# A change to a kernel

A Trainium2 kernel in raw Bass. Each change is traced through the code before it is run; then its result is given, and at the end why.

## The inputs

From the reference program:

~~~python
kernel_name = 'mk_vit_tower_d2_tok_img512_r4_68f498'
~~~

The reference program's inputs, by name, type and shape:

~~~text
x: float32 [64, 3, 64, 64]
L0_tok_W: float32 [128, 768]
L0_tok_b: float32 [128]
L0_attn_W_in: float32 [512, 128]
L0_attn_b_in: float32 [512]
L0_attn_W_out: float32 [128, 256]
L0_attn_b_out: float32 [128]
L0_ffn_Wg: float32 [128, 8]
L0_ffn_W1: float32 [8, 128, 128]
L0_ffn_b1: float32 [8, 128]
L0_ffn_W2: float32 [8, 128, 128]
L0_ffn_b2: float32 [8, 128]
L0_ffn_gamma: float32 [8, 128]
L0_ffn_beta: float32 [8, 128]
L1_attn_Wq: float32 [8, 128, 128]
L1_attn_bq: float32 [8, 128]
L1_attn_Wk: float32 [8, 128, 128]
L1_attn_bk: float32 [8, 128]
L1_attn_Wv: float32 [8, 128, 128]
L1_attn_bv: float32 [8, 128]
L1_attn_Wo: float32 [1024, 128]
L1_ffn_gate_w: float32 [8, 128]
L1_ffn_biases: float32 [8]
L1_ffn_w1: float32 [8, 128, 256]
L1_ffn_w3: float32 [8, 128, 256]
L1_ffn_w2: float32 [8, 256, 128]
L1_ffn_sw1: float32 [128, 256]
L1_ffn_sw3: float32 [128, 256]
L1_ffn_sw2: float32 [256, 128]
~~~

## The kernel

This version passes the check below. Parts that the changes do not touch are left out, as marked.

~~~python
import math
import concourse.bass as bass
from concourse import mybir
from contextlib import ExitStack
ALU = mybir.AluOpType
ACT = mybir.ActivationFunctionType
AX = mybir.AxisListType
F32 = mybir.dt.float32
F32R = mybir.dt.float32r
BF16 = mybir.dt.bfloat16
U32 = mybir.dt.uint32
I32 = mybir.dt.int32
P = 128
D = 128
TOK = 1024
NT = TOK // P
HALVES = 2
HT = NT // HALVES
HC = HT * P
SEQ = 16
KC = 6
HG = 2
E0 = 8
E1 = 9
NH = 8
# ... lines 26 to 31 left out
def build(nc, t, out):
    with ExitStack() as ctx:
        def sb(name, shape, dt=F32):
            return ctx.enter_context(nc.sbuf_tensor(name, shape, dt))
        def sem(name):
            return ctx.enter_context(nc.semaphore(name))
        bank = [ctx.enter_context(nc.psum_tensor(f"bank{i}", [P, 512], F32)) for i in range(8)]
        x_in = sb("x_in", [P, NT, KC, P])
        x_place = x_in[:, :, :, :].rearrange("p i c k -> p (i c k)")
# ... lines 41 to 45 left out
        att_b = smalls[:, 4:4 + 3 * NH].rearrange("p (a n) -> p a n", n=NH)
# ... lines 47 to 54 stand in the diff
        m0_gamma = sb("m0_gamma", [P, E0, D])
# ... lines 56 to 59 left out
        ones = sb("ones", [P, P])
# ... lines 61 to 72 left out
        gru_bn = sb("gru_bn", [P, HG])
        gru_bh = sb("gru_bh", [P, HG])
        GH = sb("GH", [P, NH, D], F32R)
        GL = sb("GL", [P, NH, D], F32R)
        U = sb("U", [P, NH, D])
        bqk = sb("bqk", [P, NH])
        att_small = sb("att_small", [P, 3 * NH])
        att_ob = sb("att_ob", [P, D])
        w1H = sb("w1H", [P, E0, P], F32R)
        w1L = sb("w1L", [P, E0, P], F32R)
        w2_mean = sb("w2_mean", [P, E0])
        w2c = sb("w2c", [P, E0, D])
# ... lines 85 to 91 left out
        w13 += [w[:, :].rearrange("p (a c) n -> p a c n", a=2) for w in (w1H, w1L, GH, GL)]
# ... lines 93 to 95 left out
        hb = sb("hb", [P, NT, D])
        stats = sb("stats", [P, NT, 6])
        mv = sb("mv", [P, NT, 2])
        ve = sb("ve", [P, NT])
        rstd = sb("rstd", [P, NT])
        nmean = sb("nmean", [P, NT])
        shift = sb("shift", [P, NT])
        xn = sb("xn", [P, HALVES, HT, D])
# ... lines 104 to 106 left out
        gru = sb("gru", [P, 4 * HG, HC])
        gf = gru[:, 0:HG]
# ... lines 109 to 115 stand in the diff
        score_q = sb("score_q", [P, 2, 2 * NH, BLK])
# ... lines 117 to 127 left out
        comb1 = sb("comb1", [P, E1, NT])
# ... lines 129 to 135 stand in the diff
        coef = sb("coef", [P, 2, HT])
# ... lines 137 to 142 left out
        smalls_ld = sem("smalls_ld")
# ... lines 144 to 146 left out
        att_vo_ld = sem("att_vo_ld")
# ... lines 148 to 153 left out
        gru_hb = sem("gru_hb")
# ... lines 155 to 158 left out
        act_step = sem("act_step")
        tok_mm = sem("tok_mm")
        tok_ev = sem("tok_ev")
# ... lines 162 to 164 left out
        xn_rdy = sem("xn_rdy")
# ... lines 166 to 169 left out
        gru_split = sem("gru_split")
# ... lines 171 to 176 stand in the diff
        der_mm = sem("der_mm")
        der_hi = sem("der_hi")
        der_lo = sem("der_lo")
        small_mm = sem("small_mm")
        small_ev = sem("small_ev")
        bqk_rdy = sem("bqk_rdy")
        b2_parts = sem("b2_parts")
        b2x_rdy = sem("b2x_rdy")
        w2c_rdy = sem("w2c_rdy")
# ... lines 186 to 199 left out
        cf_rdy = sem("cf_rdy")
# ... lines 201 to 207 stand in the diff
        q_mm = sem("q_mm")
# ... lines 209 to 218 left out
        av_mm = sem("av_mm")
        av_hb = sem("av_hb")
        av_ev = sem("av_ev")
# ... lines 222 to 233 left out
        def half(a, hf):
            return a[:, hf * HT:(hf + 1) * HT]
        def cols(hf):
# ... lines 237 to 246 stand in the diff
            if u == U1 - 1 and i >= 2:
# ... lines 248 to 250 left out
        def _(sp):
            sp.dma_start(tok_w[:], t["tok_w"]).then_inc(tok_ld, 16)
            for i in range(NT):
                if i >= AHEAD:
                    sp.wait_ge(x_ld[i - AHEAD], 16)
# ... lines 256 to 258 left out
            sp.wait_ge(x_ld[NT - AHEAD], 16)
            sp.dma_start(m0_w1[:], t["m0_w1"]).then_inc(w1_ld, 16)
            sp.wait_ge(x_ld[NT - 2], 16)
            for dst, name in ((wqT, "wqT"), (wkT, "wkT")):
                sp.dma_start(dst, t[name]).then_inc(att_qk_ld, 16)
            sp.dma_start(gru_wo[:], t["gru_wo"]).then_inc(gru_o_ld, 16)
            sp.dma_start(m0_w2[:], t["m0_w2"]).then_inc(w2_ld, 16)
            for dst, name in ((wvT, "wvT"), (wo, "wo")):
                sp.dma_start(dst, t[name]).then_inc(att_vo_ld, 16)
            sp.dma_start(m0_gamma[:], t["m0_gamma"].unsqueeze(0).broadcast_to([P, E0, D])).then_inc(gamma_ld, 16)
# ... lines 269 to 281 left out
        def _(g):
            steps = [0]
            def step(ins):
                steps[0] += 1
                ins.then_inc(pool_step, 1)
                g.wait_ge(pool_step, steps[0])
# ... lines 288 to 301 left out
            first, second = slice(0, SEQ), slice(SEQ, BLK)
# ... lines 303 to 307 left out
            def root(n, hf):
                g.wait_ge(ln_var, n + 1)
                g.tensor_tensor(half(rstd, hf), half(ve, hf), expo[:], ALU.pow).then_inc(ln_rstd, 1)
                if n in ON_ACT:
                    g.wait_ge(ln_rstd, n + 1)
                    g.tensor_tensor(half(shift, hf), half(nmean, hf), half(rstd, hf), ALU.mult).then_inc(ln_shift, 1)
            g.wait_ge(smalls_ld, 16)
            g.tensor_tensor(bqk[:], att_b[:, 0], att_b[:, 1], ALU.mult).then_inc(bqk_rdy, 1)
            g.wait_ge(gru_w_ld, 16)
            step(g.tensor_tensor(gruH[:], gru_w[:], zero[:].broadcast_to([P, 4 * P]), ALU.add))
            g.tensor_tensor(gruL[:], gru_w[:], gruH[:].bitcast(F32), ALU.subtract).then_inc(gru_split, 1)
            def split_w1(e):
                g.wait_ge(w1_ld, 16)
# ... lines 321 to 329 stand in the diff
                g.tensor_tensor(half(gw2, hf)[:, :, 2 - count:2],
                                base_e[:, 0:HT * count].rearrange("p (i k) -> p i k", k=count), tiles,
# ... lines 332 to 356 stand in the diff
                g.wait_ge(u_rdy, u + 1)
# ... lines 358 to 380 stand in the diff
                g.wait_ge(m1_ld, 16 * 2)
                if e in (4, 5):
                    g.wait_ge(h_mm, U0)
                if e in (6, 7):
                    g.wait_ge(q_mm, HALVES * NH)
                g.tensor_tensor(high, m1_w13[:, e], zero[:].unsqueeze(2).broadcast_to([P, 4, P]),
                                ALU.add).then_inc(w13_high, 1)
                g.wait_ge(w13_high, e + 1)
                g.tensor_tensor(low, m1_w13[:, e], high.bitcast(F32), ALU.subtract).then_inc(w13_rdy, 1)
            def att_bias(hf):
                g.wait_ge(small_ev, 2)
                g.tensor_tensor(half(hb, hf), half(h, hf), att_ob[:].unsqueeze(1).broadcast_to([P, HT, D]),
                                ALU.add).then_inc(av_hb, 1)
            g.wait_ge(xn_rdy, 6)
# ... lines 395 to 398 left out
            root(6, 0)
# ... lines 400 to 403 left out
        def _(act):
            act.dma_start(rows[:], t["rows"].unsqueeze(0).broadcast_to([P, 2 * D + E0])).then_inc(rows_ld, 16)
            act.dma_start(smalls[:], t["smalls"]).then_inc(smalls_ld, 16)
# ... lines 407 to 410 left out
            def high_part(n, hf):
                act.wait_ge(xt_mm, n + 1)
                act.activation(xH[:, cols(hf)], bank[7][:], ACT.Copy).then_inc(xh_rdy, 1)
            def normalise(n, hf):
                act.wait_ge(ln_shift, ON_ACT.index(n) + 1)
                if n >= 2:
                    act.wait_ge(xt_mm, n - 1)
                for i in range(HT):
                    ti = hf * HT + i
                    ins = act.activation(xn[:, hf, i], h[:, ti], ACT.Identity, bias=shift[:, ti:ti + 1],
                                         scale=rstd[:, ti:ti + 1])
                ins.then_inc(xn_rdy, 1)
            def whole(n, hf):
                act.wait_ge(xl_rdy, n + 1)
                act.activation(xT[:, cols(hf)], bank[7][:], ACT.Copy).then_inc(xt_rdy, 1)
            def gru_sigmoids(hf, c):
                act.wait_ge(gru_mm, HG * hf + c + 1)
                if hf:
                    act.wait_ge(gru_scan, c + 1)
# ... lines 430 to 469 stand in the diff
                if u >= 2:
                    act.wait_ge(y_mm, u - 1)
                act.activation(hid0[:, u % 2], bank[4 + u % 2][:], ACT.Relu,
                               bias=m0_b1[:, u % E0:u % E0 + 1]).then_inc(hid_rdy, 1)
            def square(u):
                act.wait_ge(y_mm, u + 1)
                if u:
                    act.wait_ge(ss_rdy, u)
                for i in range(HT):
                    ins = act.activation(sqy[:, i], y0(u)[:, i * D:(i + 1) * D], ACT.Square,
                                         accum_out=ss[:, u % 4, i:i + 1])
                ins.then_inc(ss_rdy, 1)
            def deviation(u):
                act.wait_ge(ss_rdy, u + 1)
                if u >= 4:
# ... lines 485 to 519 stand in the diff
                act.wait_ge(q_mm, NH * hf + i + 1)
                if i == 0 and hf:
                    act.wait_ge(s_mm, 2)
                act.activation(qT[:, i], bank[Q_BANKS[(NH * hf + i) % 3]][:], ACT.Identity,
                               bias=att_small[:, i:i + 1]).then_inc(q_ev, 1)
# ... lines 525 to 527 left out
            def z_out(hf, tp):
                for j in range(4):
                    n = 4 * (2 * hf + tp) + j
                    act.wait_ge(z_mm, n + 1)
# ... lines 532 to 538 stand in the diff
            high_part(5, 1)
# ... lines 540 to 568 left out
        def _(pe):
# ... lines 570 to 573 left out
            def transposes(n, hf):
                pe.wait_ge(xn_rdy, n + 1)
# ... lines 576 to 586 left out
            def tokens(i):
                pe.wait_ge(x_ld[i], 16)
                if i >= 2:
                    pe.wait_ge(tok_ev, i - 1)
# ... lines 591 to 594 left out
            def gru_in(hf):
                x_ready(hf)
                for c in range(HG):
                    if hf:
                        pe.wait_ge(gru_sig, c + 1)
                        pe.wait_ge(gru_cand, c + 1)
# ... lines 601 to 604 left out
            def gru_project(hf):
                pe.wait_ge(gru_scan, HG * (hf + 1))
                pe.wait_ge(gru_o_ld, 16)
                for i in range(HT):
                    dst = bank[7 if hf else 4][:]
                    for c in range(HG):
                        ins = pe.matmul(dst[:, i * D:(i + 1) * D], gh[hf][:, c, i * P:(i + 1) * P], gru_wo[:, c],
# ... lines 612 to 623 stand in the diff
                tokens(i)
            transposes(0, 0)
            tokens(NT - 2)
            pe.wait_ge(gru_split, 1)
# ... lines 628 to 651 stand in the diff
                    ins = pe.matmul(bank[6 if n == 2 else 7][:, i * E0:(i + 1) * E0], xT[:, i * P:(i + 1) * P], weights,
# ... lines 653 to 659 left out
                three(bank[4 + u % 2][:], w1H[:, e], w1L[:, e], xH[:, cols(hf)], xL[:, cols(hf)]).then_inc(h_mm, 1)
# ... lines 661 to 673 stand in the diff
                    ins = pe.matmul(y0(u)[:, i * D:(i + 1) * D], hid0[:, u % 2, i * P:(i + 1) * P], w2c[:, e],
                                    start=False, stop=i == HT - 1, skip_group_check=True)
                ins.then_inc(y_mm, 1)
# ... lines 677 to 683 stand in the diff
                    ins = pe.matmul(bank[6][0:E0, i * P:(i + 1) * P], comb0[:, :, hf * HT + i], ident[:],
                                    start=True, stop=True)
                ins.then_inc(gT_mm, 1)
            def betas(hf):
                pe.wait_ge(gT_ev, hf + 1)
                pe.wait_ge(beta_ld, 16)
                for i in range(HT):
                    ins = pe.matmul(bank[6][:, i * D:(i + 1) * D], gT[:, hf, i * P:(i + 1) * P], m0_beta[:],
                                    start=True, stop=True)
                ins.then_inc(beta_mm, 1)
# ... lines 694 to 705 stand in the diff
            for u in range(U0):
                w2_product(u)
                if u + 2 < U0:
# ... lines 709 to 711 left out
                if u == 1:
                    pe.wait_ge(xt_rdy, 1)
# ... lines 714 to 729 stand in the diff
                for i in heads:
# ... lines 731 to 733 left out
                    three(bank[Q_BANKS[n % 3]][:], GH[:, i], GL[:, i],
                          xH[:, cols(hf)], xL[:, cols(hf)]).then_inc(q_mm, 1)
            def r_project(hf):
                pe.wait_ge(xt_rdy, HALVES + hf + 1)
# ... lines 738 to 744 stand in the diff
                                    start=True, stop=True)
                ins.then_inc(r_mm, 1)
            def scores(hf, tp):
                pe.wait_ge(q_ev, NH * (hf + 1))
                if hf:
                    pe.wait_ge(s_ev, tp + 1)
                else:
                    pe.wait_ge(u_rdy, U0)
                for i in range(2):
                    for j in range(4):
                        c = (2 * tp + i) * P + BLK * j
                        tok = hf * HC + c
                        ins = pe.matmul(v3(bank[2 + tp][BLK * j:BLK * (j + 1), i * 256:(i + 1) * 256], BLK),
                                        xT[:, tok:tok + BLK], qT[:, :, c:c + BLK], start=True, stop=False,
                                        skip_group_check=True)
                    for j in range(4):
                        ins = pe.matmul(v3(bank[2 + tp][BLK * j:BLK * (j + 1), i * 256:(i + 1) * 256], BLK),
                                        own_img[:], other_img[:].unsqueeze(1).broadcast_to([P, NH, BLK]),
                                        start=False, stop=True, skip_group_check=True)
                ins.then_inc(s_mm, 1)
            def attend(hf, tp):
# ... lines 766 to 772 left out
                for i in range(2):
                    for j in range(4):
                        rows = slice(BLK * j, BLK * (j + 1))
                        ins = pe.matmul(bank[Z_BANKS[j]][:, i * NH * BLK:(i + 1) * NH * BLK], xn[rows, hf, 2 * tp + i],
# ... lines 777 to 780 left out
            def project(hf, i):
# ... lines 782 to 785 left out
                for n in range(NH):
                    ins = pe.matmul(dst[:, i * D:(i + 1) * D], zT[hf][:, n, i * P:(i + 1) * P], U[:, n],
# ... lines 788 to 800 stand in the diff
            attend(0, 0)
            scores(1, 0)
            scores(1, 1)
# ... lines 804 to 815 left out
            def w13_products(u):
                e, hf = u % E1, u // E1
                pe.wait_ge(w13_rdy, e + 1)
                high, low = w13[e]
                for c in range(2):
# ... lines 821 to 823 left out
                    three(bank[r][:], high[:, c], low[:, c], xH[:, cols(hf)], xL[:, cols(hf)]).then_inc(a_mm, 1)
# ... lines 825 to 843 left out
            pe.wait_ge(av_ev, 2 * HALVES)
# ... lines 845 to 858 left out
        def _(v):
            steps = [0]
            def step(ins):
# ... lines 862 to 910 stand in the diff
            v.wait_ge(consts, 1)
# ... lines 912 to 915 left out
            def tokens_out(i):
                v.wait_ge(tok_mm, i + 1)
# ... lines 918 to 928 stand in the diff
                step(v.tensor_scalar(b2_mean[:], b2_mean[:], 1.0 / D, None, ALU.mult))
                step(v.tensor_scalar(b2c[:], m0_b2[:], b2_mean[:], None, ALU.subtract))
                step(v.tensor_copy(b2H[:], b2c[:]))
                v.tensor_copy(b2p[0:LOW, :], b2H[0:LOW, :].bitcast(F32))
                v.tensor_tensor(b2p[LOW:2 * LOW, :], b2c[LOW:2 * LOW, :], b2H[LOW:2 * LOW, :].bitcast(F32),
                                ALU.subtract).then_inc(b2_parts, 1)
            def candidate(hf, c):
                v.wait_ge(gru_sig, HG * hf + c + 1)
                v.scalar_tensor_tensor(gs[:, c], bank[c][:], gru_bh[:, c:c + 1], gs[:, c],
# ... lines 938 to 965 stand in the diff
                idf, second_w = scratch(b, 136, 2), scratch(b, 144, E0)
                one, cb = half(eq, hf), half(first_w, hf)
                step(v.tensor_copy(idf, half(idx, hf)[:, :, 0:2]))
                step(v.tensor_tensor(one, half(iota8, hf), idf[:, :, 0:1].broadcast_to([P, HT, E0]), ALU.is_equal))
                step(v.tensor_tensor(cb, one, w[:, :, 0:1].broadcast_to([P, HT, E0]), ALU.mult))
                step(v.tensor_tensor(one, half(iota8, hf), idf[:, :, 1:2].broadcast_to([P, HT, E0]), ALU.is_equal))
                step(v.tensor_tensor(second_w, one, w[:, :, 1:2].broadcast_to([P, HT, E0]), ALU.mult))
                return v.tensor_tensor(out_comb, cb.rearrange("p i e -> p e i"),
                                       second_w.rearrange("p i e -> p e i"), ALU.add)
            def two_best(hf):
                v.wait_ge(gate_mm, hf + 1)
                lg = v3(bank[6 + hf][:, hf * HT * E0:(hf + 1) * HT * E0], E0)
# ... lines 978 to 980 left out
                v.tensor_tensor(half(gwt, hf)[:, :, 0:1], half(top, hf)[:, :, 1:2], half(top, hf)[:, :, 0:1],
                                ALU.subtract).then_inc(gate_dif, 1)
# ... lines 983 to 986 left out
            def gates(hf):
                v.wait_ge(gate_exp, hf + 1)
                w = scratch(3, 128, 2)
                step(v.tensor_scalar(w[:, :, 0], half(gw2, hf)[:, :, 1], 1.0, None, ALU.add))
                step(v.reciprocal(w[:, :, 0], w[:, :, 0]))
# ... lines 992 to 1003 stand in the diff
                v.reciprocal(inv[:, k], sd[:, u % 4]).then_inc(inv_rdy, 1)
                v.wait_ge(inv_rdy, u + 1)
                v.tensor_tensor(coef[:, k], inv[:, k], comb0[:, e, hf * HT:(hf + 1) * HT], ALU.mult).then_inc(cf_rdy, 1)
                v.wait_ge(cf_rdy, u + 1)
                if u >= 2:
                    v.wait_ge(added, u - 1)
# ... lines 1010 to 1052 stand in the diff
                                ALU.add).then_inc(r_ev, 1)
                v.wait_ge(r_ev, hf + 1)
            def less_maximum(hf, tp, meanwhile=None):
# ... lines 1056 to 1060 left out
                if meanwhile:
                    meanwhile()
# ... lines 1063 to 1065 left out
                step(v.tensor_tensor(row[:, 0], row[:, 0], r, ALU.add))
                step(v.tensor_tensor(row[:, 1], row[:, 0], r, ALU.subtract))
                v.tensor_tensor(score_q[:, tp], score_q[:, tp], row[:, 1].unsqueeze(2).broadcast_to([P, 2 * NH, BLK]),
                                ALU.subtract).then_inc(s_sub, 1)
            def probabilities(hf, tp):
                m = 2 * hf + tp
                v.wait_ge(s_exp, m + 1)
                step(v.tensor_reduce(row[:, 2], score_q[:, tp], AX.X, ALU.add))
                step(v.reciprocal(row[:, 3], row[:, 2]))
                step(v.tensor_tensor(score_q[:, tp], score_q[:, tp],
                                     row[:, 3].unsqueeze(2).broadcast_to([P, 2 * NH, BLK]), ALU.mult))
                if hf:
# ... lines 1078 to 1084 stand in the diff
            query_constants(1)
            probabilities(0, 1)
            less_maximum(1, 0)
# ... lines 1088 to 1097 stand in the diff
                    v.wait_ge(silu_rdy, q + 1)
# ... lines 1099 to 1101 left out
                    v.tensor_tensor(hid1[:, u % 2, c], sa[:, r], bank[3 + r][:], ALU.mult).then_inc(hid1_rdy, 1)
            def accumulate(u):
# ... lines 1104 to 1106 left out
                for i in range(HT):
# ... lines 1108 to 1111 left out
                    ti = hf * HT + i
                    ins = v.scalar_tensor_tensor(h[:, ti], y1(u, i)[:, i * D:(i + 1) * D], comb1[:, e, ti:ti + 1],
                                                 h[:, ti], ALU.mult, ALU.add)
# ... lines 1115 to 1117 left out
            def biased_best(hf):
# ... lines 1119 to 1126 left out
                v.tensor_scalar(half(gwt, hf), half(top, hf)[:, :, 0:2], -1.0, None, ALU.mult).then_inc(gate_dif, 1)
# ... lines 1128 to 1159 left out
def kernel(**inputs):
    import numpy as np
    import concourse.bacc as bacc
    from concourse.bass_utils import run_bass_kernel_spmd
    a = {k: np.asarray(v) for k, v in inputs.items()}
    B = a["x"].shape[0]
    x = a["x"].reshape(B, 3, 4, 16, 4, 16).transpose(1, 3, 5, 0, 2, 4).reshape(KC, P, NT, P).transpose(2, 1, 0, 3)
    host = {
        "x": x,
        "tok_w": a["L0_tok_W"].T.reshape(KC, P, D).transpose(1, 0, 2),
        "rows": np.concatenate([a["L0_tok_b"], a["L0_attn_b_out"], a["L1_ffn_biases"]]),
        "smalls": np.concatenate([a["L0_attn_b_in"].reshape(4, P).T, a["L1_attn_bq"].T, a["L1_attn_bk"].T,
                                  a["L1_attn_bv"].T, a["L0_ffn_Wg"], a["L0_ffn_b1"].T, a["L1_ffn_gate_w"].T], axis=1),
# ... lines 1173 to 1179 stand in the diff
        "m0_w2": a["L0_ffn_W2"].transpose(1, 0, 2),
# ... lines 1181 to 1183 left out
        "m1_w13": np.concatenate([np.concatenate([a["L1_ffn_sw1"][None], a["L1_ffn_w1"]]),
                                  np.concatenate([a["L1_ffn_sw3"][None], a["L1_ffn_w3"]])],
                                 axis=2).transpose(1, 0, 2).reshape(D, E1, 4, P),
        "m1_w2": np.concatenate([a["L1_ffn_sw2"][None], a["L1_ffn_w2"]]).reshape(E1, 2, P, D).transpose(2, 0, 1, 3),
# ... lines 1188 to 1190 left out
    for name, value in host.items():
        arrays[f"in_{name}"] = np.ascontiguousarray(value)
# ... lines 1193 to 1196 left out
    return r.results[0]["out"].reshape(B, SEQ, D)
~~~

## The check

Each version is built for the chip and then run in the instruction-level simulator with its race detector on. The run must end, and the outputs must be finite and agree with the reference within bounds. A version can fail by a data race, a semaphore race, a deadlock, NaN or inf, wrong values, a read of memory that it has not written, or a refusal by the build. The simulator fills memory that was never written with NaN and refuses most reads of bytes that still belong to an earlier tile.

## Change 1, to the kernel above

~~~diff
--- before.py
+++ after.py
@@ -47,8 +47,10 @@
         m0_gate, m0_b1, m1_gate = (smalls[:, 4 + 3 * NH + i * E0:4 + 3 * NH + (i + 1) * E0] for i in range(3))
         gru_w = sb("gru_w", [P, 4 * P])
         gru_wo = sb("gru_wo", [P, HG, D])
-        att_w = sb("att_w", [P, 4, NH, D])
-        wkT, wvT, wo, wqT = (att_w[:, i] for i in range(4))
+        att_w = sb("att_w", [P, 4 * NH * D + NH])
+        wkT = att_w[:, 0:NH * (D + 1)].rearrange("p (n d) -> p n d", d=D + 1)
+        wvT, wo, wqT = (att_w[:, i * NH * D + NH:(i + 1) * NH * D + NH].rearrange("p (n d) -> p n d", d=D)
+                        for i in range(1, 4))
         m0_w1 = sb("m0_w1", [P, E0, P])
         m0_w2 = sb("m0_w2", [P, E0, D])
         m0_b2 = sb("m0_b2", [B2_ROWS, D])
@@ -109,7 +111,7 @@
         gz = gru[:, HG:2 * HG]
         gs = gru[:, 2 * HG:3 * HG]
         gh = [gru[:, 3 * HG:4 * HG], x_place[:, 6 * HC:(6 + HG) * HC].rearrange("p (a c) -> p a c", c=HC)]
-        qT = att_w[:, :, :, :].rearrange("p a n d -> p (a n d)").rearrange("p (n c) -> p n c", c=HC)
+        qT = att_w[:, 0:NH * HC].rearrange("p (n c) -> p n c", c=HC)
         zT = [x_place[:, 0:NH * HC].rearrange("p (n c) -> p n c", c=HC), gru[:]]
         rr = sb("rr", [P, HALVES, HT, NH])
         pT = sb("pT", [P, 2, 2 * NH, BLK])
@@ -129,7 +131,7 @@
         hid0 = x_place[:, 0:2 * HC].rearrange("p (a c) -> p a c", c=HC)
         gT = x_place[0:E0, 2 * HC:4 * HC].rearrange("p (a c) -> p a c", c=HC)
         uu = x_place[:, 4 * HC:6 * HC].rearrange("p (a i d) -> p a i d", a=2, d=D)
-        der_all = [x_place[:, (8 + i) * HC:(9 + i) * HC].rearrange("p (a d) -> p a d", d=D) for i in range(2)]
+        der_all = x_place[:, 8 * HC:10 * HC].rearrange("p (a d) -> p a d", d=D)
         sqy = sb("sqy", [P, HT, D])
         ss = sb("ss", [P, 4, HT])
         sd = sb("sd", [P, 4, HT])
@@ -171,6 +173,7 @@
         gru_mm = sem("gru_mm")
         gru_sig = sem("gru_sig")
         gru_cand = sem("gru_cand")
+        gru_prod = sem("gru_prod")
         gru_scan = sem("gru_scan")
         gru_out = sem("gru_out")
         gru_ev = sem("gru_ev")
@@ -201,7 +204,6 @@
         u_rdy = sem("u_rdy")
         added = sem("added")
         h_done = sem("h_done")
-        bt_rdy = sem("bt_rdy")
         gT_mm = sem("gT_mm")
         gT_ev = sem("gT_ev")
         beta_mm = sem("beta_mm")
@@ -237,10 +239,12 @@
             return slice(hf * HC, (hf + 1) * HC)
         def v3(ap, n):
             return ap.rearrange("p (a b) -> p a b", b=n)
-        DERIVED, AHEAD = 2, 3
+        AHEAD = 3
         Q_BANKS, Z_BANKS = (4, 5, 1), (4, 5, 6, 7)
         U0, U1 = HALVES * E0, HALVES * E1
-        ON_ACT = (0, 1, 2, 3, 7)
+        ON_ACT = (1, 7)
+        BETA_UNITS = (5, 14)
+        G_HEADS, U_HEADS = ((0, 3), (3, 6), (6, 8)), ((0, 4), (4, 8))
         def y0(u):
             return bank[u % 3]
         def y1(u, i):
@@ -321,9 +325,18 @@
                 g.tensor_tensor(w1H[:, e], m0_w1[:, e], zero[:].broadcast_to([P, P]), ALU.add).then_inc(w1_high, 1)
                 g.wait_ge(w1_high, e + 1)
                 g.tensor_tensor(w1L[:, e], m0_w1[:, e], w1H[:, e].bitcast(F32), ALU.subtract).then_inc(w1_rdy, 1)
-            def derived_low(i, high, low):
-                g.wait_ge(der_hi, i + 1)
-                g.tensor_tensor(low, der_all[i], high.bitcast(F32), ALU.subtract).then_inc(der_lo, 1)
+            def derived_low(n0, n1, batches):
+                g.wait_ge(der_hi, batches)
+                g.tensor_tensor(GL[:, n0:n1], der_all[:, n0:n1], GH[:, n0:n1].bitcast(F32),
+                                ALU.subtract).then_inc(der_lo, 1)
+            def product(c):
+                g.wait_ge(gru_cand, HG + c + 1)
+                g.tensor_tensor(gz[:, c], gz[:, c], gs[:, c], ALU.mult).then_inc(gru_prod, 1)
+            def centre_w2(e0, e1):
+                g.wait_ge(act_step, 1)
+                g.tensor_tensor(w2c[:, e0:e1], m0_w2[:, e0:e1],
+                                w2_mean[:, e0:e1].unsqueeze(2).broadcast_to([P, e1 - e0, D]),
+                                ALU.add).then_inc(w2c_rdy, 1)
             def gate_power(n, hf, count):
                 g.wait_ge(gate_dif, n + 1)
                 tiles = half(gwt, hf)[:, :, 0:count]
@@ -332,25 +345,32 @@
                                 ALU.pow).then_inc(gate_exp, 1)
             def gru_bias(hf):
                 g.wait_ge(rows_ld, 16)
-                g.wait_ge(xn_rdy, hf + 1)
+                g.wait_ge(tok_ev, HT * (hf + 1))
                 g.tensor_tensor(half(hb, hf), half(h, hf), gru_bo.unsqueeze(1).broadcast_to([P, HT, D]),
                                 ALU.add).then_inc(gru_hb, 1)
             root(0, 0)
             gru_bias(0)
-            split_w1(0)
-            root(1, 1)
-            split_w1(1)
-            split_w1(2)
-            root(2, 0)
-            gru_bias(1)
             g.wait_ge(b2_parts, 1)
             g.tensor_tensor(b2x[:], b2p[:].unsqueeze(1).broadcast_to([B2_ROWS, E0, D]),
                             pick[:].unsqueeze(2).broadcast_to([B2_ROWS, E0, D]), ALU.mult).then_inc(b2x_rdy, 1)
-            for e in range(3, E0):
-                split_w1(e)
-            derived_low(0, GH[:, 0:4], GL[:, 0:4])
+            split_w1(0)
+            split_w1(1)
+            root(1, 1)
+            split_w1(2)
+            split_w1(3)
+            gru_bias(1)
+            split_w1(4)
+            split_w1(5)
+            split_w1(6)
+            root(2, 0)
+            product(0)
+            centre_w2(0, 4)
+            centre_w2(4, 8)
+            product(1)
+            split_w1(7)
             gate_power(0, 0, 1)
-            derived_low(1, GH[:, 4:8], GL[:, 4:8])
+            derived_low(0, 4, 2)
+            derived_low(4, 8, 3)
             root(3, 1)
             def add_unit(u):
                 hf = u // E0
@@ -358,23 +378,14 @@
                 if u % E0:
                     g.wait_ge(added, u)
                 g.tensor_tensor(half(h, hf), half(h, hf), uu[:, u % 2], ALU.add).then_inc(added, 1)
-            def add_betas(hf, after):
-                g.wait_ge(bt_rdy, hf + 1)
-                g.wait_ge(added, after)
-                g.tensor_tensor(half(h, hf), half(h, hf), half(hb, hf), ALU.add).then_inc(h_done, 1)
-            for u in range(6):
+            for u in range(7):
                 add_unit(u)
             gate_power(1, 1, 1)
-            add_betas(0, 6)
-            g.wait_ge(h_done, 1)
-            for u in range(6, 9):
+            add_unit(7)
+            add_unit(8)
+            root(4, 0)
+            for u in range(9, U0 - 1):
                 add_unit(u)
-            root(4, 0)
-            for u in range(9, 14):
-                add_unit(u)
-            add_betas(1, 14)
-            g.wait_ge(h_done, 2)
-            add_unit(14)
             root(5, 1)
             def split_w13(e):
                 high, low = w13[e]
@@ -430,40 +441,45 @@
                 act.activation(gf[:, c], bank[2 + c][:], ACT.Sigmoid, bias=gru_bn[:, c:c + 1], scale=-1.0)
                 act.activation(gz[:, c], bank[2 + c][:], ACT.Sigmoid, bias=gru_b[:, 2 + c:3 + c])
                 act.activation(gs[:, c], bank[c][:], ACT.Sigmoid, bias=gru_b[:, c:c + 1]).then_inc(gru_sig, 1)
-            def derived_out(i, high):
+            def products_out(i):
+                n0, n1 = G_HEADS[i]
+                src = bank[6 - i % 2][:, 0:(n1 - n0) * (D + 1)].rearrange("p (n d) -> p n d", d=D + 1)
                 act.wait_ge(der_mm, i + 1)
-                ins = act.activation(high, v3(bank[5 + i % 2][:], D), ACT.Copy)
-                if i < DERIVED:
-                    ins = act.activation(der_all[i], v3(bank[5 + i % 2][:], D), ACT.Copy)
-                ins.then_inc(der_hi, 1)
+                act.activation(GH[:, n0:n1], src[:, :, 0:D], ACT.Copy)
+                act.activation(der_all[:, n0:n1], src[:, :, 0:D], ACT.Copy)
+                act.activation(att_small[:, NH + n0:NH + n1], src[:, :, D], ACT.Copy).then_inc(der_hi, 1)
+            def outputs_out(i):
+                n0, n1 = U_HEADS[i]
+                act.wait_ge(der_mm, 3 + i + 1)
+                act.activation(U[:, n0:n1], v3(bank[5 + i][:], D), ACT.Copy).then_inc(der_hi, 1)
             def w2_mean_of(e):
                 return act.activation(w2c[:, e], m0_w2[:, e], ACT.Copy, scale=-1.0 / D, accum_out=w2_mean[:, e:e + 1])
-            def w2_centre(e):
-                act.activation(w2c[:, e], m0_w2[:, e], ACT.Identity, bias=w2_mean[:, e:e + 1]).then_inc(w2c_rdy, 1)
+            def gates_out(hf):
+                act.wait_ge(gT_mm, hf + 1)
+                act.activation(gT[:, hf], bank[6][0:E0, :], ACT.Copy).then_inc(gT_ev, 1)
             act.preload_act_table(ACT.Sigmoid)
-            normalise(0, 0)
             high_part(0, 0)
             act.wait_ge(smalls_ld, 16)
             act.wait_ge(dve_step, 1)
             gru_sigmoids(0, 0)
             gru_sigmoids(0, 1)
-            derived_out(0, GH[:, 0:4])
+            products_out(0)
             normalise(1, 1)
-            derived_out(1, GH[:, 4:8])
-            act.wait_ge(small_mm, 2)
-            act.activation(att_small[:, 0:NH], bank[7][:, 0:NH], ACT.Copy).then_inc(small_ev, 1)
-            act.activation(att_ob[:], bank[7][:, D:2 * D], ACT.Copy).then_inc(small_ev, 1)
             high_part(1, 1)
+            products_out(1)
+            act.wait_ge(small_mm, 1)
+            act.activation(att_small[:, 0:NH], bank[2][:, 0:NH], ACT.Copy)
+            act.activation(att_small[:, 2 * NH:3 * NH], bank[2][:, NH:2 * NH], ACT.Copy).then_inc(small_ev, 1)
+            products_out(2)
             act.wait_ge(w2_ld, 16)
             for e in range(E0):
                 ins = w2_mean_of(e)
             ins.then_inc(act_step, 1)
-            derived_out(2, U[:, 0:4])
-            derived_out(3, U[:, 4:8])
             gru_sigmoids(1, 0)
-            normalise(2, 0)
             gru_sigmoids(1, 1)
+            outputs_out(0)
             high_part(2, 0)
+            outputs_out(1)
             whole(2, 0)
             def relu(u):
                 act.wait_ge(h_mm, u + 1)
@@ -485,35 +501,24 @@
                     act.wait_ge(u_rdy, u - 3)
                 act.activation(sd[:, u % 4], ss[:, u % 4], ACT.Sqrt, scale=1.0 / D,
                                bias=eps_c[:, 0:1]).then_inc(sd_rdy, 1)
-            act.wait_ge(act_step, 1)
             relu(0)
-            w2_centre(0)
             relu(1)
-            w2_centre(1)
-            act.wait_ge(small_mm, 3)
-            act.activation(att_small[:, NH:3 * NH], bank[2][:, 0:2 * NH], ACT.Copy).then_inc(small_ev, 1)
+            act.wait_ge(small_mm, 2)
+            act.activation(att_ob[:], bank[2][:, D:2 * D], ACT.Copy).then_inc(small_ev, 1)
             act.preload_act_table(ACT.Sqrt)
-            square(0)
-            w2_centre(2)
-            relu(2)
-            square(1)
-            w2_centre(3)
             for u in range(U0):
+                square(u)
                 deviation(u)
-                if u + 3 < U0:
-                    relu(u + 3)
-                if u == 3:
+                if u + 2 < U0:
+                    relu(u + 2)
+                if u in (2, 11):
+                    gates_out(u // E0)
+                if u == 4:
                     high_part(3, 1)
-                if u == 4:
+                if u == 5:
                     whole(3, 1)
-                if u == 12:
+                if u == 13:
                     high_part(4, 0)
-                if u + 2 < U0:
-                    square(u + 2)
-                if u + 4 < E0:
-                    w2_centre(u + 4)
-                if u == 1:
-                    normalise(3, 1)
                 if u == 14:
                     whole(4, 0)
             def q_out(hf, i):
@@ -532,7 +537,6 @@
                     act.activation(zT[hf].rearrange("p n (i j q) -> p i n j q", j=4, q=BLK)[:, 2 * tp:2 * tp + 2, :, j],
                                    bank[Z_BANKS[j]][:].rearrange("p (i n q) -> p i n q", n=NH, q=BLK),
                                    ACT.Copy).then_inc(z_ev, 1)
-            act.wait_ge(small_ev, 3)
             for i in range(NH):
                 q_out(0, i)
             act.preload_act_table(ACT.Exp)
@@ -612,12 +616,19 @@
                                         start=c == 0, stop=c == HG - 1)
                     if i % 2:
                         ins.then_inc(gru_out, 1)
-            def derive(i, left, right):
+            def head_products(i):
+                n0, n1 = G_HEADS[i]
                 if i >= 2:
                     pe.wait_ge(der_hi, i - 1)
-                for k in range(4):
-                    n = 4 * (i % 2) + k
-                    ins = pe.matmul(bank[5 + i % 2][:, k * D:(k + 1) * D], left[:, n], right[:, n],
+                for n in range(n0, n1):
+                    ins = pe.matmul(bank[6 - i % 2][:, (n - n0) * (D + 1):(n - n0 + 1) * (D + 1)], wqT[:, n], wkT[:, n],
+                                    start=True, stop=True)
+                ins.then_inc(der_mm, 1)
+            def head_outputs(i):
+                n0, n1 = U_HEADS[i]
+                pe.wait_ge(der_hi, 2 + i)
+                for n in range(n0, n1):
+                    ins = pe.matmul(bank[5 + i][:, (n - n0) * D:(n - n0 + 1) * D], wvT[:, n], wo[:, n],
                                     start=True, stop=True)
                 ins.then_inc(der_mm, 1)
             for i in range(NT - 2):
@@ -628,24 +639,23 @@
             gru_in(0)
             tokens(NT - 1)
             pe.wait_ge(att_qk_ld, 16 * 2)
+            head_products(0)
+            pe.wait_ge(smalls_ld, 16)
+            pe.wait_ge(gru_sig, 1)
+            for n in range(NH):
+                pe.matmul(bank[2][:, n:n + 1], wkT[:, n, 0:D], att_b[:, 0, n:n + 1], start=True, stop=True)
+            pe.wait_ge(bqk_rdy, 1)
+            pe.matmul(bank[2][:, NH:2 * NH], ones[:], bqk[:], start=True, stop=True).then_inc(small_mm, 1)
             pe.wait_ge(tok_ev, NT)
-            derive(0, wqT, wkT)
-            pe.wait_ge(smalls_ld, 16)
-            for n in range(NH):
-                ins = pe.matmul(bank[7][:, n:n + 1], wkT[:, n], att_b[:, 0, n:n + 1], start=True, stop=True)
-            ins.then_inc(small_mm, 1)
-            derive(1, wqT, wkT)
-            pe.wait_ge(att_vo_ld, 16 * 2)
-            for n in range(NH):
-                ins = pe.matmul(bank[7][:, D:2 * D], att_b[:, 2, n:n + 1].broadcast_to([P, P]), wo[:, n],
-                                start=n == 0, stop=n == NH - 1)
-            ins.then_inc(small_mm, 1)
-            pe.wait_ge(small_ev, 2)
+            head_products(1)
+            head_products(2)
             transposes(1, 1)
             gru_project(0)
-            derive(2, wvT, wo)
-            derive(3, wvT, wo)
+            pe.wait_ge(small_ev, 1)
             gru_in(1)
+            pe.wait_ge(att_vo_ld, 16 * 2)
+            head_outputs(0)
+            head_outputs(1)
             def logits(n, hf, weights):
                 pe.wait_ge(xt_rdy, n - 1)
                 for i in range(hf * HT, (hf + 1) * HT):
@@ -661,13 +671,13 @@
             def w2_product(u):
                 e = u % E0
                 pe.wait_ge(hid_rdy, u + 1)
-                pe.wait_ge(w2c_rdy, e + 1)
+                pe.wait_ge(w2c_rdy, 1 + e // 4)
                 if u >= 3:
                     pe.wait_ge(u_rdy, u - 2)
                 else:
                     pe.wait_ge(gru_cand, min(HG + 1 + u, 2 * HG))
                     if u == 2:
-                        pe.wait_ge(small_ev, 3)
+                        pe.wait_ge(small_ev, 2)
                 pe.matmul(v3(y0(u)[:], D), ones_r[:], b2x[:, e:e + 1].broadcast_to([B2_ROWS, HT, D]),
                           start=True, stop=False, skip_group_check=True)
                 for i in range(HT):
@@ -677,7 +687,7 @@
             def gates_across(hf):
                 pe.wait_ge(comb_rdy, hf + 1)
                 if hf:
-                    pe.wait_ge(bt_rdy, hf)
+                    pe.wait_ge(u_rdy, BETA_UNITS[0] + 1)
                 else:
                     pe.wait_ge(gate_ev, 1)
                 for i in range(HT):
@@ -694,12 +704,12 @@
             transposes(2, 0)
             pe.wait_ge(gru_sig, HG + 1)
             for n in range(NH):
-                pe.matmul(bank[2][:, n:n + 1], wqT[:, n], att_b[:, 1, n:n + 1], start=True, stop=True)
-            pe.wait_ge(bqk_rdy, 1)
-            pe.matmul(bank[2][:, NH:2 * NH], ones[:], bqk[:], start=True, stop=True).then_inc(small_mm, 1)
+                ins = pe.matmul(bank[2][:, D:2 * D], att_b[:, 2, n:n + 1].broadcast_to([P, P]), wo[:, n],
+                                start=n == 0, stop=n == NH - 1)
+            ins.then_inc(small_mm, 1)
             x_ready(2)
             w1_product(0)
-            pe.wait_ge(der_hi, 4)
+            pe.wait_ge(der_hi, 5)
             logits(2, 0, m0_gate)
             w1_product(1)
             pe.wait_ge(b2x_rdy, 1)
@@ -714,16 +724,18 @@
                     gru_project(1)
                 if u == 2:
                     gates_across(0)
+                if u == 3:
+                    betas(0)
                 if u == 4:
-                    betas(0)
                     pe.wait_ge(gru_ev, 2 * HALVES)
                     transposes(3, 1)
                 if u == 6:
                     logits(3, 1, m0_gate)
-                if u == 10:
+                if u == 11:
                     gates_across(1)
+                if u == 12:
+                    betas(1)
                 if u == 13:
-                    betas(1)
                     pe.wait_ge(gate_ev, 2)
                     transposes(4, 0)
             def q_project(hf, heads):
@@ -738,7 +750,7 @@
                 if hf:
                     pe.wait_ge(r_ev, hf)
                 else:
-                    pe.wait_ge(bt_rdy, 2)
+                    pe.wait_ge(u_rdy, BETA_UNITS[1] + 1)
                 for i in range(HT):
                     tok = (hf * HT + i) * P
                     ins = pe.matmul(bank[6][:, i * NH:(i + 1) * NH], xT[:, tok:tok + P], att_small[:, NH:2 * NH],
@@ -788,13 +800,13 @@
                                     start=n == 0, stop=n == NH - 1)
                 ins.then_inc(av_mm, 1)
             x_ready(4)
-            pe.wait_ge(der_lo, DERIVED)
+            pe.wait_ge(der_lo, 2)
             pe.wait_ge(u_rdy, U0 - 2)
             q_project(0, range(NH))
             r_project(0)
             scores(0, 0)
+            scores(0, 1)
             transposes(5, 1)
-            scores(0, 1)
             x_ready(5)
             q_project(1, range(NH))
             r_project(1)
@@ -862,49 +874,54 @@
                 steps[0] += 1
                 ins.then_inc(dve_step, 1)
                 v.wait_ge(dve_step, steps[0])
-            def variances(hf):
-                v.tensor_scalar(half(nmean, hf), half(mv, hf)[:, :, 0], -1.0, None, ALU.mult)
+            def variances(n, hf):
+                if n in ON_ACT:
+                    v.tensor_scalar(half(nmean, hf), half(mv, hf)[:, :, 0], -1.0, None, ALU.mult)
                 v.tensor_scalar(half(ve, hf), half(mv, hf)[:, :, 1], EPS, None, ALU.add).then_inc(ln_var, 1)
-            def half_stats(hf):
+            def half_stats(n, hf):
                 for i in range(hf * HT, (hf + 1) * HT):
                     ins = v.bn_stats(stats[:, i], h[:, i])
                 step(ins)
+                aggregate(n, hf)
+            def aggregate(n, hf):
                 for i in range(hf * HT, (hf + 1) * HT):
                     ins = v.bn_aggr(mv[:, i], stats[:, i])
                 step(ins)
-                variances(hf)
-            def normalise(n, hf):
+                variances(n, hf)
+            def normalise(n, hf, private=None):
                 v.wait_ge(ln_rstd, n + 1)
                 if n >= 2:
                     v.wait_ge(xt_mm, n - 1)
+                if private:
+                    rs = private[:, 384:384 + HT]
+                    step(v.tensor_copy(rs, half(rstd, hf)))
                 for i in range(HT):
                     ti = hf * HT + i
-                    ins = v.tensor_scalar(xn[:, hf, i], h[:, ti], mv[:, ti, 0:1], rstd[:, ti:ti + 1],
-                                          ALU.subtract, ALU.mult)
+                    if private:
+                        ins = v.scalar_tensor_tensor(xn[:, hf, i], h[:, ti], mv[:, ti, 0:1],
+                                                     rs[:, i:i + 1].broadcast_to([P, D]), ALU.subtract, ALU.mult)
+                    else:
+                        ins = v.tensor_scalar(xn[:, hf, i], h[:, ti], mv[:, ti, 0:1], rstd[:, ti:ti + 1],
+                                              ALU.subtract, ALU.mult)
                 ins.then_inc(xn_rdy, 1)
             def low_part(n, hf):
                 v.wait_ge(xh_rdy, n + 1)
                 v.tensor_tensor(xL[:, cols(hf)], bank[7][:], xH[:, cols(hf)].bitcast(F32),
                                 ALU.subtract).then_inc(xl_rdy, 1)
-            def residual(hf, banks, made, per_two, biased, taken, meanwhile=None):
+            def residual(n, hf, banks, made, per_two, biased, taken):
                 for i in range(0, HT, 2):
-                    n = (hf * HT + i) // 2
+                    pair = (hf * HT + i) // 2
                     tiles = slice(hf * HT + i, hf * HT + i + 2)
-                    v.wait_ge(made, per_two * (n + 2 if banks[0] is banks[1] and i == 0 else n + 1))
+                    v.wait_ge(made, per_two * (pair + 2 if banks[0] is banks[1] and i == 0 else pair + 1))
                     if biased:
                         v.wait_ge(biased, hf + 1)
                     v.tensor_tensor(h[:, tiles], v3(banks[i // 2][:, i * D:(i + 2) * D], D), hb[:, tiles],
                                     ALU.add).then_inc(taken, 1)
-                    v.wait_ge(taken, n + 1)
+                    v.wait_ge(taken, pair + 1)
                     for k in range(hf * HT + i, hf * HT + i + 2):
                         ins = v.bn_stats(stats[:, k], h[:, k])
                     step(ins)
-                    if meanwhile and i == 0:
-                        meanwhile()
-                for i in range(hf * HT, (hf + 1) * HT):
-                    ins = v.bn_aggr(mv[:, i], stats[:, i])
-                step(ins)
-                variances(hf)
+                aggregate(n, hf)
             v.wait_ge(smalls_ld, 16)
             step(v.tensor_scalar(gru_bn[:], gru_b[:, 2:4], -1.0, None, ALU.mult))
             step(v.tensor_scalar(gru_bh[:], gru_b[:, 0:2], 0.5, None, ALU.add))
@@ -918,11 +935,6 @@
                 v.tensor_tensor(h[:, i], bank[4 + i % 2][:, 0:D], tok_b, ALU.add).then_inc(tok_ev, 1)
                 v.wait_ge(tok_ev, i + 1)
                 step(v.bn_stats(stats[:, i], h[:, i]))
-            def aggregate(hf):
-                for i in range(hf * HT, (hf + 1) * HT):
-                    ins = v.bn_aggr(mv[:, i], stats[:, i])
-                step(ins)
-                variances(hf)
             def centred_b2():
                 v.wait_ge(m0_b2_ld, 16 * 2)
                 step(v.tensor_reduce(b2_mean[:], m0_b2[:], AX.X, ALU.add))
@@ -938,28 +950,36 @@
                                        ALU.add, ALU.max).then_inc(gru_cand, 1)
             def scan(hf, c):
                 v.wait_ge(gru_cand, HG * hf + c + 1)
-                v.memset(gf[:, c].rearrange("p (b s) -> p b s", s=SEQ)[:, :, 0:1], 0.0)
-                step(v.tensor_tensor(gz[:, c], gz[:, c], gs[:, c], ALU.mult))
+                ins = v.memset(gf[:, c].rearrange("p (b s) -> p b s", s=SEQ)[:, :, 0:1], 0.0)
+                if hf:
+                    step(ins)
+                    v.wait_ge(gru_prod, c + 1)
+                else:
+                    step(v.tensor_tensor(gz[:, c], gz[:, c], gs[:, c], ALU.mult))
                 v.tensor_tensor_scan(gh[hf][:, c], gf[:, c], gz[:, c], 0.0, ALU.mult, ALU.add).then_inc(gru_scan, 1)
             for i in range(NT):
                 if i == NT - 2:
                     low_part(0, 0)
                 if i == NT - 1:
                     candidate(0, 0)
-                    scan(0, 0)
                 tokens_out(i)
                 if i == 0:
                     centred_b2()
                 if i == HT - 1:
-                    aggregate(0)
-            aggregate(1)
+                    aggregate(0, 0)
+                if i == HT:
+                    normalise(0, 0)
+            aggregate(1, 1)
+            scan(0, 0)
             candidate(0, 1)
             scan(0, 1)
             low_part(1, 1)
-            residual(0, [bank[4], bank[4]], gru_out, 1, gru_hb, gru_ev)
+            residual(2, 0, [bank[4], bank[4]], gru_out, 1, gru_hb, gru_ev)
             candidate(1, 0)
+            normalise(2, 0)
             low_part(2, 0)
             scan(1, 0)
+            candidate(1, 1)
             def scratch(b, at, n):
                 return v3(bank[b][:, at:at + HT * n], n)
             def combine(hf, b, w, out_comb):
@@ -992,12 +1012,6 @@
                 step(v.tensor_tensor(w[:, :, 1], half(gw2, hf)[:, :, 1], w[:, :, 0], ALU.mult))
                 combine(hf, 3, w, comb0[:, :, hf * HT:(hf + 1) * HT]).then_inc(comb_rdy, 1)
                 v.wait_ge(comb_rdy, hf + 1)
-            def gates_out(hf):
-                v.wait_ge(gT_mm, hf + 1)
-                v.tensor_copy(gT[:, hf], bank[6][0:E0, :]).then_inc(gT_ev, 1)
-            def betas_out(hf):
-                v.wait_ge(beta_mm, hf + 1)
-                v.tensor_copy(half(hb, hf), v3(bank[6][:], D)).then_inc(bt_rdy, 1)
             def weigh(u):
                 e, hf, k = u % E0, u // E0, u % 2
                 v.wait_ge(sd_rdy, u + 1)
@@ -1010,43 +1024,42 @@
                 for i in range(HT):
                     ins = v.scalar_tensor_tensor(uu[:, k, i], y0(u)[:, i * D:(i + 1) * D], coef[:, k, i:i + 1],
                                                  m0_gamma[:, e], ALU.mult, ALU.mult)
+                if u in BETA_UNITS:
+                    step(ins)
+                    v.wait_ge(beta_mm, hf + 1)
+                    ins = v.tensor_tensor(uu[:, k], v3(bank[6][:], D), uu[:, k], ALU.add)
                 ins.then_inc(u_rdy, 1)
             two_best(0)
-            candidate(1, 1)
             scan(1, 1)
             gates(0)
             v.wait_ge(gamma_ld, 16)
-            v.wait_ge(small_ev, 3)
             for u in range(U0):
                 weigh(u)
                 if u == 0:
-                    residual(1, [bank[7], bank[7]], gru_out, 1, gru_hb, gru_ev)
+                    residual(3, 1, [bank[7], bank[7]], gru_out, 1, gru_hb, gru_ev)
                 if u == 1:
-                    gates_out(0)
+                    normalise(3, 1, bank[3])
                 if u == 3:
                     low_part(3, 1)
-                if u == 4:
-                    betas_out(0)
-                if u == 5:
+                if u == 6:
                     two_best(1)
-                if u == 6:
+                if u == 7:
                     gates(1)
                 if u == 8:
                     v.wait_ge(added, E0)
-                    half_stats(0)
+                    half_stats(4, 0)
                 if u == 10:
-                    normalise(4, 0)
-                    gates_out(1)
+                    normalise(4, 0, bank[3])
                 if u == 13:
                     low_part(4, 0)
-                    betas_out(1)
             v.wait_ge(added, U0 - 1)
             v.wait_ge(u_rdy, U0)
             v.tensor_tensor(half(h, 1), half(h, 1), uu[:, (U0 - 1) % 2], ALU.add).then_inc(h_done, 1)
-            v.wait_ge(h_done, 3)
-            half_stats(1)
+            v.wait_ge(h_done, 1)
+            half_stats(5, 1)
             def query_constants(hf):
-                v.wait_ge(small_ev, 3)
+                v.wait_ge(der_hi, 5)
+                v.wait_ge(small_ev, 2)
                 v.wait_ge(r_mm, hf + 1)
                 v.tensor_tensor(rr[:, hf], v3(bank[6][:, 0:HT * NH], NH),
                                 att_small[:, 2 * NH:3 * NH].unsqueeze(1).broadcast_to([P, HT, NH]),
@@ -1078,7 +1091,7 @@
                     v.wait_ge(z_mm, 4 * (tp + 1))
                 v.transpose(pT[:, tp].rearrange("p n b -> p (n b)"),
                             score_q[:, tp].rearrange("p n b -> p (n b)")).then_inc(pt_rdy, 1)
-            normalise(5, 1)
+            normalise(5, 1, bank[0])
             less_maximum(0, 0, lambda: low_part(5, 1))
             less_maximum(0, 1)
             probabilities(0, 0)
@@ -1088,10 +1101,10 @@
             less_maximum(1, 1)
             probabilities(1, 0)
             probabilities(1, 1)
-            residual(0, [bank[1], bank[1]], av_mm, 2, av_hb, av_ev)
-            normalise(6, 0)
+            residual(6, 0, [bank[1], bank[1]], av_mm, 2, av_hb, av_ev)
+            normalise(6, 0, bank[0])
             low_part(6, 0)
-            residual(1, [bank[2], bank[6]], av_mm, 2, av_hb, av_ev)
+            residual(7, 1, [bank[2], bank[6]], av_mm, 2, av_hb, av_ev)
             def gated(u, chunks=range(2)):
                 for c in chunks:
                     q, r = 2 * u + c, (2 * u + c) % 3
@@ -1173,7 +1186,7 @@
         "gru_w": a["L0_attn_W_in"].T,
         "gru_wo": a["L0_attn_W_out"].T.reshape(HG, P, D).transpose(1, 0, 2),
         "wqT": a["L1_attn_Wq"].transpose(2, 0, 1),
-        "wkT": a["L1_attn_Wk"].transpose(2, 0, 1),
+        "wkT": np.concatenate([a["L1_attn_Wk"].transpose(2, 0, 1), a["L1_attn_bk"].T[:, :, None]], axis=2),
         "wvT": a["L1_attn_Wv"].transpose(2, 0, 1),
         "wo": a["L1_attn_Wo"].reshape(NH, P, D).transpose(1, 0, 2),
         "m0_w1": a["L0_ffn_W1"].transpose(1, 0, 2),
~~~

### Trace

1. Hunks in order.
- `att_w` becomes [P, 4104] floats; wkT rows are 129 wide; wvT, wo and wqT shift by 8. `qT` takes the first 4096.
- `der_all` becomes one [8, D] view.
- Semaphores: `gru_prod` is new and `bt_rdy` goes.
- `ON_ACT` is (1, 7); `BETA_UNITS`, `G_HEADS` and `U_HEADS` are new.
- Pool: `derived_low` by head range, `product`, `centre_w2`, new order, no `add_betas`.
- ACT: `products_out`, `outputs_out`, `gates_out`, new unit loop.
- PE: `head_products` (banks 6, 5, 6), small products in bank 2, `head_outputs` (banks 5, 6), moved waits.
- DVE: `normalise` for n = 0, 2, 3, 4 too, with PSUM `private`; betas folded into `weigh`.
- Host: wkT gains a bk column.

2. Layout. wkT is 0:1032; i = 1 gives 1032:2056 and i = 3 gives 3080:4104, the exact end. Host wkT is [128, 8, 128] joined with `a["L1_attn_bk"].T[:, :, None]`, giving [128, 8, 129] as in the view. Growth is 32 bytes. `qT` covers the weights, but ACT writes it after `q_mm`, which follows every PE read of them.

3. Is the folded column the right vector? `wqT[:, n]` against `wkT[:, n]` gives Wq Wk^T in columns 0:128 and Wq bk in column 128. The old code formed `wqT[:, n]` with `att_b[:, 1, n:n + 1]`, the same, into att_small NH:2NH. Three heads take 387 of 512 columns. `bank[2][:, NH:2 * NH]` goes to 2NH:3NH as before. Values agree.

4. Early PSUM. Tokens 6 and 7 use banks 4 and 5. `head_products(0)` uses bank 6 and needs no eviction. Bank 2 small products follow `gru_sig` 1, after ACT read bank 2. `head_products(1)` in bank 5 follows `pe.wait_ge(tok_ev, NT)`. `head_products(2)` in bank 6 waits `der_hi` 1. `gru_in(1)` overwrites bank 2 after `small_ev` 1. `head_outputs(0)` waits `der_hi` 2 for bank 5, `head_outputs(1)` waits 3 for bank 6. `logits(2, 0)` in bank 6 and `w1_product(1)` in bank 5 come after `der_hi` 5. `att_ob` in bank 2 follows `gru_sig` 3, and `w2_product(2)` waits `small_ev` 2. No two engines meet in a bank.

5. Does the start deadlock? DVE reaches `normalise(0, 0)` after `tokens_out(4)`; PE issues tokens 0 to 5 before `transposes(0, 0)`, and token 5 needs only `tok_ev` 4. Pool's `root(0, 0)` needs `ln_var` 1, from `aggregate(0, 0)` at i = 3. ACT `normalise(1, 1)` waits `ln_shift` 1, since index of 1 in (1, 7) is 0; Pool makes it in `root(1, 1)`, which needs `ln_var` 2. PE's `transposes(1, 1)` comes after `head_products(2)`, needing `der_hi` 1, which ACT raised before that normalise. It runs through.

6. GRU second half. DVE: candidate(1,0) makes `gru_cand` 3, normalise(2,0) needs Pool `root(2, 0)`, which precedes `product(0)`; scan(1,0) waits `gru_prod` 1; candidate(1,1) makes 4; `product(1)` makes 2; two_best(0), then scan(1,1). ACT raises `act_step` before gru_sigmoids(1,0), so `centre_w2` does not block. gz and gs pass ACT to DVE by `gru_sig` and DVE to Pool by `gru_cand`; the memset is stepped. No cycle.

7. w2c. `w2_mean_of` stores minus the mean and scribbles w2c; Pool overwrites it after `act_step` 1. `w2c_rdy` reaches 1 and 2; PE waits `1 + e // 4`, so e = 3 needs 1 and e = 4 needs 2. GL: heads 0:4 need batches 0 and 1 (`der_hi` 2), heads 4:8 need 3; PE waits `der_lo` 2. All match.

8. Unit loop. ACT at u does square, deviation, relu(u+2); PE does w2_product(u), then the product for u+2. u = 0: relu(2) waits h_mm 3, y_mm 1, both from PE's u = 0. u = 11: relu(13) waits h_mm 14, which PE issues before `gates_across(1)`. The last units issue no relu. `square(u)` reuses ss[u % 4] after this engine's own deviation(u-4).

9. Betas. PE u = 2: gates_across(0); ACT u = 2: `gates_out(0)` after gT_mm 1; PE u = 3: betas(0) after gT_ev 1; DVE weigh(5): beta_mm 1. Second half: 11, 11, 12, 14 with counts of 2. Bank 6 is rewritten at u = 11 after `u_rdy` 6, the increment that follows the read of betas; `r_project(0)` waits `u_rdy` 15, after unit 14. Each half gets its betas once: unit 5 is half 0, unit 14 half 1. The added tensor_tensor has one PSUM input and its SBUF input is stepped, so it is legal and ordered.

10. Transposes within the loop. DVE after unit 3 stops in low_part(3,1) for `xh_rdy` 4. ACT gives it at u = 4, needing y_mm 5 (`u_rdy` 2), h_mm 7 and PE's transposes(3,1) at u = 4. whole(3,1) at u = 5 feeds logits at PE u = 6, two_best(1) after weigh(6), gate_power(1) after add_unit(6), gates(1) after weigh(7). half_stats(4,0) needs `added` 8, add_unit(7). root(4,0) follows add_unit(8), `u_rdy` 9, already raised. DVE after 13 needs ACT's high_part(4,0) at 13, which needs PE u = 13. No cycle.

11. Private rstd. `rs` sits at columns 384:388 of bank 3 or 0, written by a stepped fp32 copy. The later scalar_tensor_tensor reads h and mv from SBUF and only rs from PSUM; the Trainium skill's PSUM page allows one PSUM tensor input on VectorE. Printed scratch columns end at 176. PE next writes bank 3 in scores(0,1), after `u_rdy` 16. Bank 0 held y0(15); ACT's read is ordered by `sd_rdy`. PE's next printed bank 0 write, w13_products, uses the normalised xH, and so should follow normalise(6,0); its waits are left out.

12. Removed waits. ACT no longer waits `small_ev` 3 before q_out's bias read of att_small. The VectorE page's stale-read warning makes same-engine ordering worth checking: q_out waits `q_mm`, and PE waited `small_ev` 1 and 2 earlier, so the write is complete. r_project's NH:2NH follows PE's `der_hi` 5; query_constants waits 5 and 2. `h_done` now reaches only 1 and DVE waits 1; `bt_rdy` has no printed user left. Left-out lines could name either, which the print cannot show.

13. Statistics. nmean is now formed only for n = 1 and 7, the only roots that read it. `ve` of half 1 is rewritten at n = 3 after DVE waited `ln_rstd` 3, past root(1,1). gru_bias reads h after `tok_ev` 4 or 8, and residual waits `gru_hb`. These hold.

14. scores(0,1) before transposes(5,1): it needs q_ev 8 and `u_rdy` 16, neither behind that transpose.

15. Weighing. No fault is found. The riskiest new access is the in-place add of bank 6 into uu, closed by `v.wait_ge(beta_mm, hf + 1)` before it and PE's `pe.wait_ge(u_rdy, BETA_UNITS[0] + 1)` after. The residual risk lies in left-out lines. The forecast is that the version passes.

Verdict before the run: it passes the check (chance of passing: 83 in 100).

### Result

The version passed the check.

## Why change 1 passed

A near version failed with a data race:

~~~text
RaceCondition: Single-core race (core 0)
READ(gru) without proper synchronization with prior op WRITE(gru) which is DVE instruction #69, but this READ is only synchronized with DVE instructions through #67.
Prior Instruction I-2079 : DVE Memset wait:S[gru_cand]>=3 out=[dt.float32@gru_set:[[4096, 128], [16, 32]]] mode=Const constant=0 
[cut]
~~~

From that version to this one:

~~~diff
--- before.py
+++ after.py
@@ -951,6 +951,7 @@
             def scan(hf, c):
                 v.wait_ge(gru_cand, HG * hf + c + 1)
-                v.memset(gf[:, c].rearrange("p (b s) -> p b s", s=SEQ)[:, :, 0:1], 0.0)
+                ins = v.memset(gf[:, c].rearrange("p (b s) -> p b s", s=SEQ)[:, :, 0:1], 0.0)
                 if hf:
+                    step(ins)
                     v.wait_ge(gru_prod, c + 1)
                 else:
~~~

The weakest place is `scan` for `hf` = 1. The passing kernel ran the memset of `gf`, then `step(v.tensor_tensor(gz[:, c], gz[:, c], gs[:, c], ALU.mult))`. That step's wait on the later DVE instruction also covered the memset before the scan read `gf`. The change moves the second half's multiply to Pool's `product`. `v.wait_ge(gru_prod, c + 1)` proves that Pool wrote `gz`; Pool never waits for the memset, so it says nothing of `gf`.

`step(ins)` restores the order: the memset increments `dve_step` and DVE waits for that count before `tensor_tensor_scan`. The first half keeps the old stepped multiply.

The near version lacked exactly `ins =` and `step(ins)`. Its message names a DVE Memset with `S[gru_cand]>=3`, which is `scan(1, 0)` (2·1 + 0 + 1), as #69, with the READ synchronised only through #67. The reader's line is cut; it is likely the scan of `gf`.

The message shows the read unordered, and the VectorE page says that the DRAIN after each op does not make a same-engine read-after-write safe: a later DVE instruction that reads an earlier one's output needs a wait or an explicit drain between them. How stale this particular read would be on a chip is not run.

The trace in hindsight. The forecast was right. Step 6 decided it, with "the memset is stepped", but did not say that `gru_prod` leaves `gf` unordered; step 15 ranked the bank 6 add as the riskiest access instead. Step 1 is wrong about DVE's `normalise`: n = 4 was on DVE before the change, so only n = 0, 2 and 3 moved there, and `private` is passed for n = 3, 4, 5 and 6, not for 0 and 2. The slip does not touch the forecast. Recounted: `gru_cand` 3 and 4 for the second half, `gru_prod` 1 and 2, `u_rdy` 6 and 15 around the betas, `qT` 4096 of 4104 floats. Step 8 rested on left-out lines for the product at u + 2, step 11 for the waits before bank 0's next write, and step 12 for other users of `h_done` and `bt_rdy`. The pass settles these doubts for the simulator; it settles nothing on a chip.

To carry over. When an instruction is moved from DVE to another engine, check which earlier DVE writes its semaphore step also covered, and that each still has a completed wait or an explicit drain before the DVE instruction that reads it.
